# A change to a kernel

A Trainium2 kernel in raw Bass. Each change is traced through the code before it is run; then its result is given, and at the end why.

## The inputs

The reference program's inputs, by name, type and shape:

~~~text
L0_attn_x: float32 [16, 256, 256]
L0_attn_wq_codes: float32 [256, 2048]
L0_attn_wq_scales: float32 [8, 2048]
L0_attn_bq: float32 [2048]
L0_attn_wk_codes: float32 [256, 2048]
L0_attn_wk_scales: float32 [8, 2048]
L0_attn_bk: float32 [2048]
L0_attn_wv_codes: float32 [256, 2048]
L0_attn_wv_scales: float32 [8, 2048]
L0_attn_bv: float32 [2048]
L0_attn_wo_codes: float32 [2048, 256]
L0_attn_wo_scales: float32 [64, 256]
L0_attn_bo: float32 [256]
L0_ffn_gate_weight: float32 [64, 256]
L0_ffn_Wg: float32 [64, 176, 256]
L0_ffn_Wu: float32 [64, 176, 256]
L0_ffn_Wd: float32 [64, 256, 176]
L0_ffn_Sg: float32 [352, 256]
L0_ffn_Su: float32 [352, 256]
L0_ffn_Sd: float32 [256, 352]
~~~

## The kernel

This version passes the check below. Parts that the changes do not touch are left out, as marked.

~~~python
from contextlib import ExitStack
import concourse.bass as bass
from concourse import mybir
F32 = mybir.dt.float32
F16 = mybir.dt.float16
U32 = mybir.dt.uint32
I32 = mybir.dt.int32
ALU = mybir.AluOpType
ACT = mybir.ActivationFunctionType
AX = mybir.AxisListType.X
NP = 8
NH = 16
NI = NP * NH
NU = 2 * NI
D = 256
E = 64
CAP = 96
NST = 8
# ... lines 19 to 26 stand in the diff
FAR = 1.0e6
ROW = D + E + 1
NRING = 18
LATE = 6
INTO = {2: ("U", 18), 8: ("U", 19), 14: ("U", 20), 20: ("D", 6), 26: ("U", 21), 32: ("U", 22), 38: ("U",
        23), 44: ("D", 7)}
INTO.update({46 + 2 * g: ("W", g) for g in range(8)})
NB = 6
ORDER = {
    "pe": ([("S", 0), ("S", -1), ("Q", -2), ("K", -2), ("WO", 4), ("WO", 3), ("V", -6), ("PV", 2), ("PV", 1),
                ("bg", 0)],
# ... lines 38 to 48 left out
def lags(who, name):
    return [lag for part in ORDER[who] for n, lag in part if n == name]
# ... lines 51 to 55 left out
def pe_place(slot, name):
    return slot, [n for n, _ in ORDER["pe"][slot % 2]].index(name)
def slot_work(who, u, work):
    order, part = ORDER[who][u % 2], 0
    for j, (name, lag) in enumerate(order):
# ... lines 61 to 67 left out
        elif name == "bg":
            work[name](u, part, sum(n == "bg" for n, _ in order))
            part += 1
# ... lines 71 to 104 left out
TAIL_ORDER = {
    'pe': ('U0 U1 U2 U3 c34 D0 c37 U4 c40 U5 U6 c73 U7 D1 U8 U9 U10 D2 U11 U12 U13 D3 U14 U15 U16 D4 U17 D5 '
            'c83'),
    'act': ('s0 c16 h0 s1 s2 c33 h1 h2 s3 c35 h3 y0 y1 c38 s4 c43 h4 s5 s6 h5 h6 s7 h7 y2 y3 s8 h8 s9 h9 s10 '
            'h10 y4 y5 s11 h11 s12 h12 s13 h13 y6 y7 s14 h14 s15 h15 s16 h16 y8 y9 s17 h17 y10 y11 c83'),
# ... lines 110 to 112 left out
def tail_work(who, chain, work):
    for name in TAIL_ORDER[who].split():
# ... lines 115 to 119 left out
class Chain:
# ... lines 121 to 123 left out
    def step(self, engine, slot, fn, waits=(), alone=False):
        before = self.n
        self.n += 1
        if self.tail is not None and slot in (self.tail, self.tail + 101):
            slot = self.tail + self.tails
            self.tails += 1
        def run(eng):
            if not alone:
                eng.wait_ge(self.sem, before)
            for s, v in waits:
                eng.wait_ge(s, v)
            fn(eng).then_inc(self.sem, 1)
        self.plan[engine].setdefault(slot, []).append(run)
        return self.n
def build(nc, x, wc, wsc, wo_c, wo_s, bqkv, bo, gateT, sguT, sdT, ewT, ewd, out):
    ctx = ExitStack()
    with ctx:
# ... lines 141 to 144 left out
        bank = [ctx.enter_context(nc.psum_tensor(f"bank{i}", [128, 512], F32)) for i in range(8)]
        bS, bV, bO, bACC, bP0, bP1 = bank[0:2], bank[2], bank[3], bank[4:6], bank[6], bank[7]
# ... lines 147 to 155 left out
        RB = sb("RB", [128, 8192])
# ... lines 157 to 166 left out
        HT = sb("HT", [128, NP, 2, 2, 512], F16)
# ... lines 168 to 171 left out
        ident = sb("ident", [128, 128])
# ... lines 173 to 192 left out
        fST = [Af[:, g * 24:(g + 1) * 24].rearrange("p (t n) -> p t n", t=4) for g in range(NP)]
        fMV = Af[:, 192:256].rearrange("p (t n) -> p t n", t=32)
        fNW = Af[:, 256:384].rearrange("p (k t) -> p k t", k=4)
# ... lines 196 to 201 left out
        gs = sb("gs", [128, 4, 8])
# ... lines 203 to 242 left out
        OUT95 = take(256)
# ... lines 244 to 246 left out
        fin = [a.rearrange("p (k t n) -> p k t n", k=2, t=4) for a in
               [RB[:, k * 2048:(k + 1) * 2048] for k in range(4)] +
               [HTf[:, 0:2048], HTf[:, 2048:4096], Wf[:, 4224:4224 + 2048], Wf[:, 4224 + 2048:4224 + 4096]]]
        x1 = [SCf[:, 0:1024].rearrange("p (t n) -> p t n", t=4), SSf[:, 0:1024].rearrange("p (t n) -> p t n", t=4),
# ... lines 251 to 256 left out
        EG = {b: a[:, 0:704] for b, a in WHOLE.items()}
        ED = {b: a[:, 704:1216] for b, a in WHOLE.items()}
        XNf, Pf = XN[:, :, :].rearrange("p t n -> p (t n)"), P[:, :, :].rearrange("p a n -> p (a n)")
        EG[11], ED[11] = SSf[:, 0:704], XNf[:, 0:512]
        EG[12], ED[12] = Pf[:, 0:704], XNf[:, 512:1024]
        EG[13], ED[13] = flat(PH[:, :, :, :], "p b l n -> p (b l n)")[:, 0:704], flat(O[:, :, :], "p l n -> p (l n)")
        EG[14], ED[14] = flat(PT[:, :, :, :, :, :], "p b l t c q -> p (b l t c q)")[:, 0:704], Af[:, 512:1024]
        assert len(EG) == NRING and at[0] <= 16384 and 5 * 1216 <= LATE * 1024
        W95T = Wf[0:64, 0:4096]
        YL = {g: HTf[:, g * 1024:(g + 1) * 1024].rearrange("p (t n) -> p t n", t=4) for g in range(LATE, NP)}
        wix = sb("wix", [96, NB, 1], U32)
# ... lines 268 to 274 stand in the diff
        s_pt = [sem(f"s_pt{i}") for i in range(2)]
        s_x1 = [sem(f"s_x1{i}") for i in range(2)]
        s_sc = [sem(f"s_sc{i}") for i in range(2)]
        s_ew = [sem(f"s_ew{i}") for i in range(NRING)]
        s_be = [sem(f"s_be{i}") for i in range(NB)]
        s_ya = [sem(f"s_ya{i}") for i in range(2)]
        s_o95 = [sem(f"s_o95{i}") for i in range(4)]
        s_ys = [sem(f"s_ys{i}") for i in range(2)]
        s_fl = [sem(f"s_fl{i}") for i in range(NP)]
        plan = {k: {} for k in ("pe", "act", "dve", "pool", "sp")}
        XC, PO, LC = Chain(s["xc"], plan), Chain(s["po"], plan), Chain(s["lc"], plan)
# ... lines 286 to 288 left out
        def stats(ch, which, at, src, waits=()):
            v, y, a, b = (NW[which][:, k, :] for k in range(4))
            def bn(t):
                return lambda eng: eng.bn_stats(ST[which][:, t, :], src(t))
# ... lines 293 to 296 left out
            def ag(eng):
                for t in range(4):
                    r = eng.bn_aggr(MV[which][:, t, :], ST[which][:, t, :])
# ... lines 300 to 306 left out
            yield ch.step("dve", at("dve"), lambda e: e.tensor_scalar(v, MV[which][:, :, 1], EPS, None, ALU.add))
            yield ch.step("dve", at("dve"), lambda e: e.tensor_scalar(y.bitcast(I32), v.bitcast(I32), -0.5, RSQRT_MAGIC,
                                                                ALU.mult, ALU.add))
            for k in range(3):
                yield ch.step("dve", at("dve"), lambda e: e.tensor_tensor(a, y, y, ALU.mult))
                yield ch.step("dve", at("dve"), lambda e: e.scalar_tensor_tensor(out=b, in0=a, scalar=-0.5, in1=v,
                                                                           op0=ALU.mult, op1=ALU.mult))
                yield ch.step("dve", at("dve"), lambda e: e.scalar_tensor_tensor(out=y, in0=b, scalar=1.5, in1=y,
                                                                           op0=ALU.add, op1=ALU.mult))
        def normal(ch, which, at, dst, src, waits=()):
            y, b = NW[which][:, 1, :], NW[which][:, 3, :]
            yield ch.step("dve", at("dve"), lambda e: e.scalar_tensor_tensor(out=b, in0=MV[which][:, :, 0], scalar=-1.0,
                                                                       in1=y, op0=ALU.mult, op1=ALU.mult))
            def one(t):
                return lambda eng: eng.activation(dst(t), src(t), ACT.Identity, bias=NW[which][:, 3, t:t + 1],
# ... lines 322 to 340 left out
        def turn(ch, slot, at, src, c, dst, waits=(), wr=()):
            def pe(eng):
                for t in range(4):
                    r = eng.transpose(bP1[:, t * 128:(t + 1) * 128], src(t, c), ident[:, :])
                return r
            ch.step("pe", slot, pe, waits)
            ch.step("act", at("act"),
                    lambda e: e.activation(dst(0), bP1[:, :], ACT.Copy, scale=SX), wr)
            n = ch.step("dve", at("dve"),
                        lambda e: e.scalar_tensor_tensor(out=dst(1), in0=bP1[:, :], scalar=SX, in1=dst(0),
                                                         op0=ALU.mult, op1=ALU.subtract))
# ... lines 352 to 354 left out
        def k_read(slot):
            return (s["kl"], sum(i < FIRST["K"] or k_place(i) < pe_place(slot, "bg") for i in range(NI)))
# ... lines 357 to 385 left out
        def w_job(n):
# ... lines 387 to 408 left out
            def scaled(eng):
                eng.wait_ge(s_st[b], 16 * cnt)
                eng.tensor_tensor(SC_[:, b, :], SC_[:, b, :], SS_[:, b, :], ALU.mult).then_inc(s["wm"], 1)
# ... lines 412 to 414 left out
            def low(eng):
                eng.wait_ge(s["wh"], n + 1)
                eng.scalar_tensor_tensor(out=lo, in0=SC_[:, b, :], scalar=SW, in1=hi,
                                         op0=ALU.mult, op1=ALU.subtract).then_inc(s["wl"], 1)
                eng.wait_ge(s["wl"], n + 1)
                if n == 0:
                    eng.tensor_scalar(lowbits, lo.bitcast(U32), NOSIGN, None, ALU.bitwise_and).then_inc(s["lf"], 1)
                else:
                    eng.wait_ge(s["lf"], n)
                    eng.scalar_tensor_tensor(out=lowbits, in0=lo.bitcast(U32), scalar=NOSIGN, in1=lowbits,
                                             op0=ALU.bitwise_and, op1=ALU.bitwise_or).then_inc(s["lf"], 1)
# ... lines 426 to 430 left out
        def flag_jobs():
            def rows(eng):
                eng.wait_ge(s["lf"], 32)
                return eng.tensor_reduce(low1, lowbits, AX, ALU.max)
            LC.step("dve", 25, rows)
            LC.step("pe", 27, lambda e: e.transpose(bP1[0:1, 0:128], low1, ident[:, :]), [k_read(27)])
            n = LC.step("dve", 28, lambda e: e.tensor_reduce(low2, bP1[0:1, 0:128], AX, ALU.max))
# ... lines 438 to 440 left out
        def post_jobs(bp):
            g, base = bp % 4, (bp + 1) * 32
            rt = bp % 2
            last = bp + 1 == NP
# ... lines 445 to 447 left out
            for h in range(2):
                acc_free[(bp, h)] = PO.step(
                    "dve", END - 1 if last and h == 0 else at("dve"),
                    lambda e, h=h: e.scalar_tensor_tensor(out=A[:, 2 * h:2 * h + 2, :],
                                                          in0=bACC[h][:, :].rearrange("p (t n) -> p t n", t=2),
                                                          scalar=1.0 / (SO * SW),
                                                          in1=bo1[:, :].unsqueeze(1).broadcast_to([128, 2, D]),
                                                          op0=ALU.mult, op1=ALU.add),
# ... lines 456 to 459 left out
            for t in range(0, 4, n):
                PO.step(who, at(who), lambda e, t=t, n=n: e.tensor_tensor(
                    X[:, g, t:t + n, :], X[:, g, t:t + n, :], A[:, t:t + n, :], ALU.add), alone=not last and t > 0)
# ... lines 463 to 465 left out
            if bp >= 2:
                w = [(s_sc[rt], 16 * 24 * (bp // 2)), (s["hd"], 32 * (bp - 1))]
# ... lines 468 to 471 left out
            def store(eng, h, n=n):
                eng.wait_ge(s["po"], n)
                if bp and h == 0:
                    eng.wait_ge(s["hd"], 32 * bp)
                eng.dma_start(rows(Hd, h), RT[:, rt, 2 * h:2 * h + 2, 0:D]).then_inc(s["hd"], 16)
            def keep(eng, h, n=n):
                eng.wait_ge(s["po"], n)
# ... lines 479 to 489 left out
            def logits(eng):
                for t in range(4):
                    k = 0
                    for c in range(2):
                        for a, b in ((0, 0), (0, 1), (1, 0)):
                            r = eng.matmul(bP1[:, t * E:(t + 1) * E],
# ... lines 496 to 499 left out
            PO.step("pe", pe_at(2), logits, [k_read(pe_at(2)), (s["c0"], 4)])
            lg = bP1[:, 0:4 * E].rearrange("p (t e) -> p t e", t=4)
            PO.step("dve", at("dve"), lambda e: e.tensor_reduce(gm0[:, :], lg, AX, ALU.max, negate=True))
            PO.step("dve", at("dve"), lambda e: e.tensor_scalar(gm1[:, :], gm0[:, :], 1.0 / (SX * SG), None, ALU.mult))
            def gexp(eng):
                for t in range(4):
                    r = eng.activation(Sx[:, t, :], bP1[:, t * E:(t + 1) * E], ACT.Exp, bias=gm1[:, t:t + 1],
# ... lines 507 to 511 left out
            PO.step("dve", at("dve"), lambda e: e.tensor_tensor(Sx[:, :, :], Sx[:, :, :],
                                                              grec[:, :].unsqueeze(2).broadcast_to([128, 4, E]), ALU.mult))
            PO.step("dve", at("dve"), lambda e: e.tensor_reduce(
                gs[:, :, :], Sx[:, :, :].rearrange("p t (g k) -> p t g k", k=8), AX, ALU.max))
# ... lines 516 to 521 left out
            PO.step("dve", at("dve"), four(lambda e, t: e.max(g8[:, t, :], gs[:, t, :])))
            PO.step("dve", at("dve"), four(lambda e, t: e.max_index(gi[:, t, :], g8[:, t, :], gs[:, t, :])))
# ... lines 524 to 528 left out
            PO.step("dve", at("dve"), lambda e: e.tensor_tensor(
                Tm[:, :, 0:E].rearrange("p t (g k) -> p t g k", k=8),
                Sx[:, :, :].rearrange("p t (g k) -> p t g k", k=8),
                gk[:, :, :].unsqueeze(3).broadcast_to([128, 4, 8, 8]), ALU.mult))
# ... lines 533 to 537 left out
            PO.step("dve", at("dve"), lambda e: e.tensor_tensor(RT[:, rt, :, D:D + E], Tm[:, :, 0:E], M[:, :, :], ALU.mult))
            PO.step("dve", at("dve"), lambda e: e.tensor_copy(RT[:, rt, :, D + E], tid[:, 4 * bp:4 * bp + 4]))
            def pos(eng):
                for t in range(4):
                    o = bP1[:, t * E:(t + 1) * E]
# ... lines 543 to 548 left out
            pp = bP1[:, 0:4 * E].rearrange("p (t e) -> p t e", t=4)
            PO.step("dve", at("dve"), lambda e: e.scalar_tensor_tensor(
                out=W95[:, 4 * bp:4 * bp + 4, :], in0=pp, scalar=CAP - 1.5, in1=RT[:, rt, :, D:D + E],
                op0=ALU.is_ge, op1=ALU.mult))
            PO.step("dve", at("dve"), lambda e: e.scalar_tensor_tensor(
                out=KP[:, :, :], in0=pp, scalar=CAP - 1.5, in1=M[:, :, :], op0=ALU.is_lt, op1=ALU.mult))
            n = PO.step("dve", at("dve"), lambda e: e.scalar_tensor_tensor(
                out=C1[:, :, :], in0=pp, scalar=-float(E), in1=K64[:, :].unsqueeze(1).broadcast_to([128, 4, E]),
                op0=ALU.mult, op1=ALU.add))
            p1_busy[pe_at(3)] = (PO.sem, n)
            PO.step("dve", at("dve"), lambda e: e.tensor_tensor(C1[:, :, :], C1[:, :, :], KP[:, :, :], ALU.mult))
            PO.step("dve", at("dve"), four(lambda e, t: e.max(c8[:, t, :], C1[:, t, :])))
            w = [(s_sc[rt], 16 * 24 * (bp // 2))] if bp >= 2 else []
            n = PO.step("dve", at("dve"), lambda e: e.tensor_scalar(
                ix[:, rt, :, :].rearrange("p t k -> p (t k)"), c8[:, :, :].rearrange("p t k -> p (t k)"),
                -1.0, 8192.0, ALU.mult, ALU.add), w)
            for t in range(4):
                for k in range(6):
                    def scatter(eng, t=t, k=k, n=n):
                        if (bp, t * 6 + k) in REST:
                            eng.wait_ge(s["saf"], REST[bp, t * 6 + k])
                        eng.wait_ge(s["po"], n)
                        eng.wait_ge(s["bi"], 16 * 4)
# ... lines 572 to 576 left out
                    else:
                        place = at("pool")
                        plan["pool"].setdefault(place if place[0] < END else place[0], []).append(scatter)
            PO.step("dve", at("dve"), lambda e: e.tensor_reduce(
                Ms[:, :], M[:, :, :].rearrange("p t e -> p e t"), AX, ALU.add))
            PO.step("dve", at("dve"), lambda e: e.tensor_tensor(MC[:, :], MC[:, :], Ms[:, :], ALU.add))
            PO.step("dve", at("dve"), lambda e: e.scalar_tensor_tensor(
                out=Lt[:, :, :], in0=tid[:, 4 * bp:4 * bp + 4].unsqueeze(2).broadcast_to([128, 4, E]), scalar=1.0,
                in1=M[:, :, :], op0=ALU.add, op1=ALU.mult))
# ... lines 586 to 592 left out
        for bp in range(NP):
            if bp + 1 < NP:
                x_jobs(bp + 1)
            post_jobs(bp)
        A_FREE = a_free[NP - 1]
        LAST = END + 101
        PO.step("dve", LAST, lambda e: e.memset(LB[0:E, D:D + E], 1.0), [(s["wo"], NU)])
        PO.step("dve", LAST, lambda e: e.memset(LB[0:E, D + E:ROW], FAR))
        PO.step("pe", LAST, lambda e: e.transpose(bP1[0:E, 0:128], L[:, :], ident[:, :]))
        PO.step("dve", LAST, lambda e: e.tensor_reduce(lmax[:, :], bP1[0:E, 0:128], AX, ALU.max))
        PO_END = PO.step("dve", LAST, lambda e: e.tensor_scalar(lix[:, :], lmax[:, :], -1.0, 0.0, ALU.add, ALU.max))
        def last_tokens(eng):
            eng.wait_ge(s["po"], PO_END)
            eng.wait_ge(s["hd"], 32 * NP)
            eng.indirect_dma_start(LB[0:E, 0:D], None, Hd, bass.IndirectOffsetOnAxis(ap=lix[:, 0:1], axis=0),
                                   bounds_check=4095, oob_is_err=False).then_inc(s["lb"], 16)
        plan["pool"].setdefault(END + 101, []).append(last_tokens)
        def last_rows(eng):
            eng.wait_ge(s["lb"], 16)
            eng.wait_ge(s["po"], PO_END)
# ... lines 613 to 623 stand in the diff
                f(eng)
        SLOTS = range(0, END)
        def at_place(who, eng):
            return lambda u, j: [f(eng) for f in plan[who].get((u, j), [])]
        def chain_run(who, eng):
            done = [0]
            def run(n):
                for k in range(done[0], n):
                    run_plan(who, eng, END + k)
                done[0] = n
            return run
        GB = ((bS[0], bS[1]), (bV, bO))
# ... lines 636 to 638 left out
        def up_bank(k):
            return GB[k % 2 if k < 3 * LATE else 1]
        block = ctx.enter_context(nc.Block())
        @block.sync
        def _(eng):
# ... lines 644 to 654 left out
            for slot in SLOTS:
                slot_work("sp", slot, work)
                if 24 <= slot < 32 and slot % 2 == 0:
# ... lines 658 to 660 left out
                    eng.dma_start(BUF[n * 1536:(n + 1) * 1536, :].rearrange("(k p) c -> p k c", p=128),
                                  zrow[:, :].unsqueeze(1).broadcast_to([128, 12, ROW])).then_inc(s["bi"], 16)
                if slot == 48:
                    eng.wait_ge(s["wl"], 32)
                    for m in range(2):
                        eng.dma_start(sgf[:, m, :, :], sguT[m].rearrange("(c p) n -> p c n", p=128)
                                      ).then_inc(s["sw"], 16)
                    eng.dma_start(sdf[:, 0:2, :], sdT[0:256, :].rearrange("(j p) n -> p j n", p=128)
                                  ).then_inc(s["sw"], 16)
                    eng.dma_start(sdf[0:96, 2, :], sdT[256:352, :]).then_inc(s["sw"], 16)
                if 32 <= slot < 48 + 2 * (NP - LATE) and slot % 2 == 0:
                    n = (slot - 32) // 2
                    eng.wait_ge(s["S"], slot)
                    if n >= NP:
                        n += LATE - NP
                    eng.dma_start(Y[1 if slot < 48 else 0][n * 512:(n + 1) * 512, :].rearrange("(k p) c -> p k c", p=128),
                                  zrow[:, 0:D].unsqueeze(1).broadcast_to([128, 4, D])).then_inc(s["yi"], 16)
            eng.wait_ge(s["wo"], NU)
            def expert_weights(e):
                b = e % NRING
                if e >= NRING:
                    eng.wait_ge(s["eo"], e - NRING + 1)
                elif b in (7, 8, 9, 16, 17):
                    eng.wait_ge(s["sg"], 3 * (((b - 6 if b < 10 else b - 12) * 1216 - 1) // 1024 + 1))
                eng.dma_start(EG[b], ewT[e]).then_inc(s_ew[b], 16)
                eng.dma_start(ED[b][0:88, :], ewd[e]).then_inc(s_ew[b], 16)
            def expert_rows(e):
                b = e % NB
                if e >= NB:
                    eng.wait_ge(s["eow"], e - NB + 1)
                    eng.wait_ge(s["wix"], e - NB + 1)
# ... lines 692 to 695 left out
            for e in range(3, 7):
                eng.wait_ge(s["saf"], e - 1)
                expert_weights(e)
            eng.wait_ge(s["swl"], 4)
# ... lines 700 to 704 left out
            eng.wait_ge(s["po"], A_FREE)
            for e in range(10, 15):
                eng.wait_ge(s["saf"], e - 5)
# ... lines 708 to 714 left out
            eng.wait_ge(s["dd"], 16)
# ... lines 716 to 722 left out
            for e in range(E):
                if e + NRING < E:
                    expert_weights(e + NRING)
                if e + NB < E:
                    expert_rows(e + NB)
                eng.wait_ge(s["eow"], e + 1)
                eng.dma_start(OUT95[e:e + 1, :], OW[CAP - 1:CAP, e % 4, :]).then_inc(s_o95[e % 4], 16)
                if 55 <= e < 59:
                    g = e - 55
                    eng.wait_ge(s["eo"], 54)
                    eng.dma_start(x1[g], Xd[g * 512:(g + 1) * 512, :].rearrange("(t p) d -> p t d", p=128)
# ... lines 734 to 746 stand in the diff
        @block.gpsimd
        def _(eng):
            cg = [0]
            def c(ins, wait=False):
                ins.then_inc(s["cg"], 1)
                cg[0] += 1
                if wait:
                    eng.wait_ge(s["cg"], cg[0])
            c(eng.memset(ident[:, :], 0.0), True)
            c(eng.affine_select(out=ident[:, :], in_=ident[:, :], compare_op=ALU.not_equal, fill=1.0, base=0,
                                pattern=[[-1, 128]], channel_multiplier=1))
# ... lines 758 to 770 left out
            def norm(w):
                eng.wait_ge(s["r"], w + 1)
                for t in range(2):
                    p = P[:, w % 2, t * 256:(t + 1) * 256]
                    r = eng.tensor_scalar(p, p, rr[:, w % 4, t:t + 1], SP_, ALU.mult, ALU.mult)
# ... lines 776 to 783 left out
            for slot in range(END, END + 102):
                run_plan("pool", eng, slot)
            for k in range(2):
                eng.wait_ge(s_ys[k], 16 * ((LATE + 1 - k) // 2))
            eng.wait_ge(s["yi"], 16 * (2 * NP - LATE))
            for e in range(E):
                eng.wait_ge(s["eow"], e + 1)
                eng.wait_ge(s["wix"], e + 1)
                if e >= 2:
                    eng.wait_ge(s_ya[e % 2], 16 * (e // 2))
# ... lines 794 to 814 stand in the diff
            PASS = ((0, 0), (0, 1), (1, 0))
            def passes(w, low):
                return [p for p in PASS if low or p[w] == 0]
            def proj_qk(i, m, low):
                bp, h = i // NH, i % NH
                bk_ = bP0 if m == 0 else bP1
                eng.wait_ge(s["xc"], xt_ready[bp])
                if bp == 0:
                    eng.wait_ge(s["wl"], w_ready[(m, h // 4, 1)])
                if m == 0:
# ... lines 825 to 836 left out
            def proj_v(j, low):
# ... lines 838 to 844 left out
                for c in range(2):
                    for a, b in passes(1, low):
                        r = eng.matmul(bV[:, :], XT[:, bp % 2, a, c, t * 128:(t + 1) * 128],
# ... lines 848 to 851 left out
            def scores(u):
# ... lines 853 to 858 left out
                for t in range(2):
                    r = eng.matmul(bS[u % 2][:, t * 256:(t + 1) * 256],
# ... lines 861 to 863 left out
            def pv(u):
# ... lines 865 to 871 left out
                for kc in range(2):
                    for a, b in PASS:
                        r = eng.matmul(bO[:, q * 256:(q + 1) * 256],
# ... lines 875 to 878 left out
            def proj_o(u, low):
# ... lines 880 to 883 left out
                if h == 0 and bp:
                    eng.wait_ge(s["po"], acc_free[(bp - 1, q)])
                eng.wait_ge(s["ol"], i + 1)
                n = len(passes(1, low))
                for t in range(2):
                    for k, (a, b) in enumerate(passes(1, low)):
                        r = eng.matmul(bACC[q][:, t * 256:(t + 1) * 256], O[:, a, q * 256 + t * 128:q * 256 + (t + 1) * 128],
                                       W[:, 3, b, h * 256:(h + 1) * 256], start=(h == 0 and t == 0 and k == 0),
                                       stop=(h == NH - 1 and k == n - 1), skip_group_check=True)
# ... lines 893 to 907 left out
            eng.wait_ge(s["lc"], LOW_READY)
# ... lines 909 to 913 left out
            def shared_up(k):
                g, j = divmod(k, 3)
                M_ = MT[j]
                if k == 0:
                    eng.wait_ge(s["swl"], 4)
# ... lines 919 to 922 left out
                if k >= 2:
                    eng.wait_ge(s["saf"], k if k >= 3 * LATE else k - 1)
                if j == 0:
                    eng.wait_ge(s["po"], ht_ready[g])
# ... lines 927 to 933 left out
                r.then_inc(s["sg"], 1)
            def shared_down(g):
                eng.wait_ge(s["sal"], 3 * (g + 1))
                for t in range(4):
                    if t % 2 == 0:
                        if g == 0:
                            eng.wait_ge(s["po"], acc_free[(NP - 1, t // 2)])
                        else:
                            eng.wait_ge(s["sy"], 2 * (g - 1) + t // 2 + 1)
                    q = 0
                    for j in range(3):
                        for a, b in PASS:
                            r = eng.matmul(bACC[t // 2][:, t % 2 * 256:(t % 2 + 1) * 256],
# ... lines 947 to 949 left out
                    r.then_inc(s["sdn"], 1)
            def w95_turn(g):
                if g == 0:
                    eng.wait_ge(s["sy"], 2 * NP)
                    eng.wait_ge(s["po"], PO_END)
                if g >= 2:
                    eng.wait_ge(s["wtc"], g - 1)
                for t in range(4):
                    r = eng.transpose(bACC[g % 2][0:E, t * 128:(t + 1) * 128], W95[:, 4 * g + t, :], ident[:, :])
                r.then_inc(s["wt"], 1)
            pe_piece = {"U": shared_up, "D": shared_down, "W": w95_turn}
            tail_work("pe", chain_run("pe", eng), pe_piece)
            def e_turn(e):
                b = e % NB
                eng.wait_ge(s_be[b], 16 * (e // NB + 1))
                if e >= 1:
                    eng.wait_ge(s["ebt"], e)
                for c in range(2):
                    r = eng.transpose(bP0[:, c * CAP:(c + 1) * CAP],
                                      BE[0:CAP, b, c * 128:(c + 1) * 128], ident[0:CAP, 0:CAP])
                r.then_inc(s["et"], 1)
            def e_up(e):
                b = e % NRING
                eng.wait_ge(s_ew[b], 32 * (e // NRING + 1))
                eng.wait_ge(s["ebt"], e + 1)
                if e >= 2:
                    eng.wait_ge(s["eac"], e - 1)
                else:
                    eng.wait_ge(s["saf"], 3 * LATE)
                for m in range(2):
                    for j in range(2):
                        for c in range(2):
                            o = (m * 2 + c) * 176 + j * 88
                            r = eng.matmul(bS[e % 2][0:88, (m * 2 + j) * CAP:(m * 2 + j + 1) * CAP],
                                           EG[b][:, o:o + 88], BT[:, e % 2, c * CAP:(c + 1) * CAP],
                                           start=(c == 0), stop=(c == 1))
                r.then_inc(s["eg"], 1)
            def e_down(e):
                b = e % NRING
                eng.wait_ge(s["eac"], e + 1)
                if e >= 1:
                    eng.wait_ge(s["eow"], e)
                else:
                    eng.wait_ge(s["po"], PO_END)
                for j in range(2):
                    r = eng.matmul(bP1[0:CAP, 0:256], ac2[0:88, e % 2, j, :],
                                   ED[b][0:88, j * 256:(j + 1) * 256], start=(j == 0), stop=(j == 1))
                r.then_inc(s["eo"], 1)
            for e in range(E + 2):
                if e < E:
                    e_turn(e)
                if 0 <= e - 1 < E:
                    e_up(e - 1)
                if 0 <= e - 2 < E:
                    e_down(e - 2)
# ... lines 1005 to 1035 stand in the diff
                h = i % NH
                eng.wait_ge(s["q"], i + 1)
                if i >= 2:
                    eng.wait_ge(s["S"], 2 * i - 2)
                if i == 0:
                    eng.wait_ge(s["c0"], 2)
                eng.activation(QK[:, i % 2, 0, :], bP0[:, :], ACT.Identity, bias=bqk[:, 0, h:h + 1],
                               scale=SCALE / (SX * SW)).then_inc(s["ql"], 1)
            def v_high(j):
                eng.wait_ge(s["v"], j + 1)
                if j >= 8:
                    eng.wait_ge(s["pv"], 8 * (j // 4 - 1))
                eng.activation(V[:, j // 4 % 2, 0, j % 4, :], bV[:, :], ACT.Copy, scale=SV / (SX * SW)
# ... lines 1049 to 1054 left out
            def o_high(i):
# ... lines 1056 to 1059 left out
                eng.activation(O[:, 0, :], bO[:, :], ACT.Identity, bias=bqk[:, 2, h:h + 1]
                               ).then_inc(s["oh"], 1)
            def exp(u):
# ... lines 1063 to 1065 left out
                for t in range(2):
                    r = eng.activation(P[:, u % 2, t * 256:(t + 1) * 256], bS[u % 2][:, t * 256:(t + 1) * 256],
                                       ACT.Exp, bias=nm0[:, u % 4, t:t + 1],
# ... lines 1069 to 1078 left out
            def shared_high(n):
                hi, f = SHARED[n][0], SHARED[n][2]
                if n == 0:
                    eng.wait_ge(s["sw"], 16 * 4)
                    eng.wait_ge(s["q"], NI)
                eng.activation(hi, f, ACT.Copy, scale=SG).then_inc(s["swh"], 1)
# ... lines 1085 to 1088 left out
            def act_silu(k):
                g, j = divmod(k, 3)
                eng.wait_ge(s["sg"], k + 1)
                if k >= 2:
                    eng.wait_ge(s["saf"], k - 1)
                eng.activation(sl[0:MT[j], k % 2, :], up_bank(k)[0][0:MT[j], :], ACT.Silu, scale=1.0 / (SX * SG)
                               ).then_inc(s["ssl"], 1)
            def act_high(k):
                g, j = divmod(k, 3)
                eng.wait_ge(s["saf"], k + 1)
                if g >= 2:
                    eng.wait_ge(s["sdn"], 4 * (g - 1))
                eng.activation(ah[0:MT[j], g % 2, 0, j, :], af[0:MT[j], k % 2, :], ACT.Copy).then_inc(s["sah"], 1)
            def act_down(n):
                g, h = divmod(n, 2)
                eng.wait_ge(s["sdn"], 4 * g + 2 * h + 2)
                if 2 <= g < LATE:
                    eng.wait_ge(s_ys[g % 2], 16 * (g // 2))
                y = YL[g] if g >= LATE else yst[:, g % 2, :, :]
                eng.activation(y[:, 2 * h:2 * h + 2, :].rearrange("p t n -> p (t n)"), bACC[h][:, :],
                               ACT.Copy, scale=1.0 / (SA * SG)).then_inc(s["sy"], 1)
                if h and g < LATE:
                    eng.wait_ge(s["sy"], 2 * (g + 1))
# ... lines 1112 to 1114 left out
            def w95_out(g):
                eng.wait_ge(s["wt"], g + 1)
                eng.activation(W95T[:, g * 512:(g + 1) * 512], bACC[g % 2][0:E, :], ACT.Copy).then_inc(s["wtc"], 1)
            def e_silu(e):
                eng.wait_ge(s["eg"], e + 1)
                if e >= 2:
                    eng.wait_ge(s["eac"], e - 1)
                eng.activation(sl2[0:88, e % 2, :], bS[e % 2][0:88, 0:192], ACT.Silu).then_inc(s["esl"], 1)
            def e_out(e):
                eng.wait_ge(s["eo"], e + 1)
# ... lines 1125 to 1127 left out
                eng.activation(OW[0:CAP, e % 4, :], bP1[0:CAP, 0:256], ACT.Copy,
                               scale=BE[0:CAP, e % NB, D + e:D + e + 1]).then_inc(s["eow"], 1)
            for e in range(E + 2):
                if 0 <= e - 1 < E:
                    e_silu(e - 1)
                if 0 <= e - 2 < E:
                    e_out(e - 2)
                if e - 1 in INTO and INTO[e - 1][0] == "U":
                    act_high(INTO[e - 1][1])
                if e in INTO:
                    what, n = INTO[e]
                    if what == "U":
                        act_silu(n)
                    elif what == "D":
                        act_down(2 * n)
# ... lines 1143 to 1156 stand in the diff
            eng.tensor_scalar(bqk[:, 0, :], bqk[:, 0, :], SCALE, None, ALU.mult).then_inc(s["c0"], 1)
            eng.tensor_scalar(bqk[:, 2, :], bqk[:, 2, :], SO, None, ALU.mult).then_inc(s["c0"], 1)
            run_plan("dve", eng, PRO)
            def k_out(i):
                h = i % NH
                eng.wait_ge(s["k"], i + 1)
                if i >= 2:
                    eng.wait_ge(s["S"], 2 * i - 2)
                eng.tensor_scalar(QK[:, i % 2, 1, :], bP1[:, :], 1.0 / (SX * SW), bqk[:, 1, h:h + 1],
                                  ALU.mult, ALU.add).then_inc(s["kl"], 1)
            def v_low(j):
                eng.wait_ge(s["vh"], j + 1)
                eng.scalar_tensor_tensor(out=V[:, j // 4 % 2, 1, j % 4, :], in0=bV[:, :], scalar=SV / (SX * SW),
                                         in1=V[:, j // 4 % 2, 0, j % 4, :], op0=ALU.mult, op1=ALU.subtract
# ... lines 1171 to 1176 left out
            eng.tensor_scalar(gT[:, 0, :, :], gTf[:, :, :], SG, None, ALU.mult).then_inc(s["c0"], 1)
            eng.wait_ge(s["c0"], 3)
            eng.scalar_tensor_tensor(out=gT[:, 1, :, :], in0=gTf[:, :, :], scalar=SG, in1=gT[:, 0, :, :],
                                     op0=ALU.mult, op1=ALU.subtract).then_inc(s["c0"], 1)
# ... lines 1181 to 1183 left out
            def row_max(u):
                eng.wait_ge(s["S"], u + 1)
                eng.tensor_reduce(nm0[:, u % 4, :], bS[u % 2][:, :].rearrange("p (t k) -> p t k", t=2), AX,
                                  ALU.max, negate=True).then_inc(s["mx"], 1)
            def o_low(i):
                h = i % NH
                eng.wait_ge(s["oh"], i + 1)
                eng.scalar_tensor_tensor(out=O[:, 1, :], in0=bO[:, :], scalar=bqk[:, 2, h:h + 1],
                                         in1=O[:, 0, :], op0=ALU.add, op1=ALU.subtract
# ... lines 1193 to 1196 left out
            def shared_low(n):
                hi, lo, f = SHARED[n]
                eng.wait_ge(s["swh"], n + 1)
                eng.scalar_tensor_tensor(out=lo, in0=f, scalar=SG, in1=hi, op0=ALU.mult, op1=ALU.subtract
                                         ).then_inc(s["swl"], 1)
# ... lines 1202 to 1205 left out
            def dve_af(k):
                j = k % 3
                if k >= 2:
                    eng.wait_ge(s["sal"], k - 1)
                eng.wait_ge(s["ssl"], k + 1)
                eng.scalar_tensor_tensor(out=af[0:MT[j], k % 2, :], in0=up_bank(k)[1][0:MT[j], :],
                                         scalar=SA / (SX * SG), in1=sl[0:MT[j], k % 2, :],
                                         op0=ALU.mult, op1=ALU.mult).then_inc(s["saf"], 1)
            def dve_low(k):
                g, j = divmod(k, 3)
                eng.wait_ge(s["sah"], k + 1)
                eng.tensor_tensor(ah[0:MT[j], g % 2, 1, j, :], af[0:MT[j], k % 2, :],
                                  ah[0:MT[j], g % 2, 0, j, :], ALU.subtract).then_inc(s["sal"], 1)
            tail_work("dve", chain_run("dve", eng), {"a": dve_af, "l": dve_low})
            def e_rows(e):
                eng.wait_ge(s["et"], e + 1)
                if e >= 2:
                    eng.wait_ge(s["eg"], e - 1)
                eng.tensor_copy(BT[:, e % 2, :], bP0[:, 0:192]).then_inc(s["ebt"], 1)
                if e >= NB:
                    eng.wait_ge(s_ya[e % 2], 16 * ((e - NB) // 2 + 1))
                eng.tensor_copy(wix[:, e % NB, :], BE[0:CAP, e % NB, ROW - 1:ROW]).then_inc(s["wix"], 1)
            def e_act(e):
                eng.wait_ge(s["esl"], e + 1)
                if e >= 2:
                    eng.wait_ge(s["eo"], e - 1)
                eng.tensor_tensor(ac2[0:88, e % 2, :, :].rearrange("p j n -> p (j n)"), bS[e % 2][0:88, 192:384],
                                  sl2[0:88, e % 2, :], ALU.mult).then_inc(s["eac"], 1)
            for e in range(E + 1):
                if e < E:
                    e_rows(e)
                if e >= 1:
                    e_act(e - 1)
                if e - 1 in INTO and INTO[e - 1][0] == "U":
                    dve_low(INTO[e - 1][1])
                if e in INTO and INTO[e][0] == "U":
                    dve_af(INTO[e][1])
            fd = [0]
            def step(ins):
# ... lines 1245 to 1282 stand in the diff
    from concourse import mybir as _mybir
    from concourse.bass_utils import run_bass_kernel_spmd as _run
    g = {k: _np.asarray(v) for k, v in inputs.items()}
    at = lambda n: g["L0_attn_" + n]
    ff = lambda n: g["L0_ffn_" + n]
    gu = _np.stack([ff("Wg"), ff("Wu")], 1)
    arrays = {
        "in_x": at("x").reshape(4096, 256),
        "in_wc": _np.stack([at("wq_codes"), at("wk_codes"), at("wv_codes")]),
        "in_ws": _np.repeat(_np.stack([at("wq_scales"), at("wk_scales"), at("wv_scales")]), 32, axis=1),
        "in_oc": at("wo_codes"),
# ... lines 1294 to 1310 left out
~~~

## The check

Each version is built for the chip and then run in the instruction-level simulator with its race detector on. The run must end, and the outputs must be finite and agree with the reference within bounds. A version can fail by a data race, a semaphore race, a deadlock, NaN or inf, wrong values, a read of memory that it has not written, or a refusal by the build. The simulator fills memory that was never written with NaN and refuses most reads of bytes that still belong to an earlier tile.

## Change 1, to the kernel above

~~~diff
--- before.py
+++ after.py
@@ -19,8 +19,14 @@
 SCALE = 128.0 ** -0.5
 SX, SW, SV, SP_, SO = 4.0, 4.0, 2.0, 64.0, 128.0
 SG, SA = 64.0, 64.0
-BATCH = ((0, 1), (2, 3), (4, 5), (6,), (7,))
-POOL_LAST = "s0 s1 s2 s3 x0 s4 x1 s5 x2 x3 s6 s7 x4 x5 x6 x7"
+GROUPS = (6, 7, 0, 1, 2, 3, 4, 5)
+BATCH = ((0, 1), (2, 3, 4), (5, 6, 7), (8, 9, 10), (11, 12, 13), (14, 15))
+MIXED = (13, 15)
+PLAIN = [i for i in range(16) if i not in MIXED]
+AHEAD = 4
+POOL_LAST = ("s0 s1 s2 s3 s4 s5 s6 s7 x0 s8 x1 s9 x2 s10 x3 s11 x4 s12 x5 s13 x6 s14 x7 s15 "
+             "x8 x9 x10 x11 x12 x14").split()
+DVE_LAST = "b0 b1 b2 b3 b4 b5 v13 v15".split()
 EPS = 1e-5
 RSQRT_MAGIC = float(0x5F3759DF)
 NOSIGN = 0x7FFF7FFF
@@ -268,7 +274,7 @@
         lmax = sb("lmax", [64, 1])
         lix = sb("lix", [64, 1], U32)
         names = ("c0 cg cd gt S e r pn ph pl pv oh ol wo q ql k kl v vh vl xc po wm wh wl "
-                 "lf lc xr fo hd bi yi dd lb sw swh swl sg ssl saf sah sal sdn sy et ebt eg esl eac eo eow wix wt wtc fa fp fd fs fn fx fy").split()
+                 "lf lc xr fo hd bi yi dd lb sw swh swl sg ssl saf sah sal sdn sy et ebt eg esl eac eo eow wix wt wtc fa fp fd fs fn fb fx fy").split()
         s = {n: sem(f"s_{n}") for n in names + ["mx"]}
         s_x = [sem(f"s_x{i}") for i in range(4)]
         s_st = [sem(f"s_st{i}") for i in range(NST)]
@@ -613,11 +619,16 @@
             eng.wait_ge(s["bi"], 16 * 4)
             eng.dma_start(BUF[(CAP - 1) * E:CAP * E, :], LB[0:E, :]).then_inc(s["dd"], 16)
         plan["sp"].setdefault(END + 101, []).append(last_rows)
-        LB_ = ((bACC[0], bACC[1]), (bV, bO), (bS[0], bS[1]), (bP0, bP1))
+        LB_ = (bACC[0], bACC[1], bV, bO, bS[0], bS[1], bP1)
+        NL = len(LB_)
+        root = bP0[:, 0:64].rearrange("p (k t) -> p k t", k=2)
+        MV_ = bP0[:, 128:192].rearrange("p (t n) -> p t n", n=2)
         def half(a, h):
             return a[:, 2 * h:2 * h + 2, :].rearrange("p t n -> p (t n)")
-        def batch_of(g):
-            return [g in b for b in BATCH].index(True)
+        def batch_of(i):
+            return [i in b for b in BATCH].index(True)
+        def place(i):
+            return GROUPS[i // 2], i % 2
         def run_plan(who, eng, slot, k=0, n=1):
             fs = plan[who].get(slot, [])
             for f in fs[len(fs) * k // n:len(fs) * (k + 1) // n]:
@@ -734,13 +745,14 @@
                                   ).then_inc(s["xr"], 16)
             for k in range(2):
                 eng.wait_ge(s_ya[k], 16 * 32)
-            for g in range(NP):
+            for g in GROUPS:
                 for k in range(2):
                     eng.dma_start(fin[g][:, k, :, :], Y[k][g * 512:(g + 1) * 512, :].rearrange(
                         "(t p) d -> p t d", p=128)).then_inc(s_fl[g], 16)
-            for g in range(NP):
-                eng.wait_ge(s["fx"], g + 1)
-                eng.wait_ge(s["fy"], g + 1)
+            for n, g in enumerate(GROUPS):
+                eng.wait_ge(s["fx"], sum(1 for i in PLAIN if i < 2 * n + 2))
+                if any(i < 2 * n + 2 for i in MIXED):
+                    eng.wait_ge(s["fy"], sum(1 for i in MIXED if i < 2 * n + 2))
                 eng.dma_start(out[g * 512:(g + 1) * 512, :].rearrange("(t p) d -> p t d", p=128), fin[g][:, 0, :, :]
                               ).then_inc(s["fo"], 16)
             eng.wait_ge(s["fo"], 16 * NP)
@@ -794,21 +806,22 @@
                 eng.indirect_dma_start(Y[e % 2], bass.IndirectOffsetOnAxis(ap=wix[:, e % NB, :], axis=0),
                                        OW[0:CAP, e % 4, :], None, bounds_check=4095, oob_is_err=False,
                                        compute_op=ALU.add).then_inc(s_ya[e % 2], 16)
-            def last_sum(g):
+            def last_sum(i):
+                g, h = place(i)
                 f = fin[g]
                 eng.wait_ge(s_fl[g], 32)
-                for h in range(2):
-                    r = eng.tensor_tensor(half(f[:, 0], h), half(f[:, 0], h), half(f[:, 1], h), ALU.add)
-                r.then_inc(s["fa"], 1)
-            def last_x1(g):
-                f = fin[g]
-                eng.wait_ge(s["fn"], 2 * g + 1)
+                eng.tensor_tensor(half(f[:, 0], h), half(f[:, 0], h), half(f[:, 1], h), ALU.add
+                                  ).then_inc(s["fa"], 1)
+            def last_x1(i):
+                g, h = place(i)
+                f = half(fin[g][:, 0], h)
+                eng.wait_ge(s["fn"], PLAIN.index(i) + 1)
                 if g < 4:
                     eng.wait_ge(s["xr"], 64)
                 else:
                     eng.wait_ge(s["po"], PO_END)
-                eng.tensor_tensor(half(f[:, 0], 0), half(f[:, 0], 0), half(x1[g], 0), ALU.add).then_inc(s["fx"], 1)
-            for name in POOL_LAST.split():
+                eng.tensor_tensor(f, f, half(x1[g], h), ALU.add).then_inc(s["fx"], 1)
+            for name in POOL_LAST:
                 (last_sum if name[0] == "s" else last_x1)(int(name[1:]))
         @block.tensor
         def _(eng):
@@ -1005,31 +1018,36 @@
                 if e in INTO:
                     pe_piece[INTO[e][0]](INTO[e][1])
             eng.wait_ge(s["wtc"], NP)
+            def last_part(i, part):
+                g, h = place(i)
+                if i >= NL and part != "sum" and (part == "yl" or g < LATE):
+                    if i - NL in MIXED:
+                        eng.wait_ge(s["fy"], MIXED.index(i - NL) + 1)
+                    else:
+                        eng.wait_ge(s["fn"], PLAIN.index(i - NL) + 1)
+                if part == "sum":
+                    eng.wait_ge(s["fa"], i + 1)
+                for t in range(2):
+                    n = 4 * g + 2 * h + t
+                    lhs, rhs = {"yl": lambda: (ident[:, :], YL[g][:, 2 * h + t, :]),
+                                "over": lambda: (W95T[:, n * 128:(n + 1) * 128], OUT95[0:E, :]),
+                                "sum": lambda: (ident[:, :], fin[g][:, 0, 2 * h + t, :])}[part]()
+                    r = eng.matmul(LB_[i % NL][:, t * 256:(t + 1) * 256], lhs, rhs,
+                                   start=(t == 0 and (part == "yl" or part == "over" and g < LATE)),
+                                   stop=(t == 1 and part == "sum"), skip_group_check=True)
+                if part == "sum":
+                    r.then_inc(s["fp"], 1)
+            LATER = [i for i in range(2 * NP) if place(i)[0] >= LATE]
+            for i in LATER:
+                last_part(i, "yl")
             for k in range(4):
                 eng.wait_ge(s_o95[k], 16 * E // 4)
-            def last_over(g):
-                if g >= 4:
-                    eng.wait_ge(s["fn"], 2 * (g - 4) + 2)
-                for t in range(4):
-                    eng.matmul(LB_[g % 4][t // 2][:, t % 2 * 256:(t % 2 + 1) * 256],
-                               W95T[:, (4 * g + t) * 128:(4 * g + t + 1) * 128], OUT95[0:E, :],
-                               start=(t % 2 == 0), stop=False, skip_group_check=True)
-                if g >= LATE:
-                    for t in range(4):
-                        eng.matmul(LB_[g % 4][t // 2][:, t % 2 * 256:(t % 2 + 1) * 256], ident[:, :],
-                                   YL[g][:, t, :], start=False, stop=False, skip_group_check=True)
-            def last_add(g):
-                eng.wait_ge(s["fa"], g + 1)
-                for t in range(4):
-                    r = eng.matmul(LB_[g % 4][t // 2][:, t % 2 * 256:(t % 2 + 1) * 256], ident[:, :],
-                                   fin[g][:, 0, t, :], start=False, stop=(t % 2 == 1), skip_group_check=True)
-                r.then_inc(s["fp"], 1)
-            for g in range(4):
-                last_over(g)
-            for g in range(NP):
-                if g >= 4:
-                    last_over(g)
-                last_add(g)
+            for i in range(AHEAD):
+                last_part(i, "over")
+            for i in range(2 * NP):
+                last_part(i, "sum")
+                if i + AHEAD < 2 * NP:
+                    last_part(i + AHEAD, "over")
         @block.scalar
         def _(eng):
             def q_out(i):
@@ -1143,14 +1161,22 @@
                         act_down(2 * n + 1)
                     else:
                         w95_out(n)
-            for g in range(NP):
-                eng.wait_ge(s["fs"], batch_of(g) + 1)
-                for h in range(2):
-                    for t in (2 * h, 2 * h + 1):
-                        c = 4 * g + t
-                        r = eng.activation(fin[g][:, 0, t, :], LB_[g % 4][h][:, t % 2 * 256:(t % 2 + 1) * 256],
+            for i in range(2 * NP):
+                g, h = place(i)
+                eng.wait_ge(s["fs"], batch_of(i) + 1)
+                if i in MIXED:
+                    if g < 4:
+                        eng.wait_ge(s["xr"], 64)
+                    else:
+                        eng.wait_ge(s["po"], PO_END)
+                for t in range(2):
+                    c, k = 2 * i + t, 2 * h + t
+                    if i in MIXED:
+                        r = eng.activation(x1[g][:, k, :], x1[g][:, k, :], ACT.Identity, bias=fNW[:, 3, c:c + 1])
+                    else:
+                        r = eng.activation(fin[g][:, 0, k, :], LB_[i % NL][:, t * 256:(t + 1) * 256],
                                            ACT.Identity, bias=fNW[:, 3, c:c + 1], scale=fNW[:, 1, c:c + 1])
-                    r.then_inc(s["fn"], 1)
+                r.then_inc(s["fb"] if i in MIXED else s["fn"], 1)
         @block.vector
         def _(eng):
             eng.wait_ge(s["cd"], 16 * 2)
@@ -1245,38 +1271,37 @@
                 ins.then_inc(s["fd"], 1)
                 fd[0] += 1
                 eng.wait_ge(s["fd"], fd[0])
-            def last_stats(gs):
-                for g in gs:
-                    eng.wait_ge(s["fp"], g + 1)
-                    for t in range(4):
-                        r = eng.bn_stats(fST[g][:, t, :], LB_[g % 4][t // 2][:, t % 2 * 256:(t % 2 + 1) * 256])
+            def last_stats(n):
+                for i in BATCH[n]:
+                    eng.wait_ge(s["fp"], i + 1)
+                    for t in range(2):
+                        r = eng.bn_stats(fST[i // 2][:, i % 2 * 2 + t, :], LB_[i % NL][:, t * 256:(t + 1) * 256])
                 step(r)
-                c0, c1 = 4 * gs[0], 4 * gs[-1] + 4
+                c0, c1 = 2 * BATCH[n][0], 2 * BATCH[n][-1] + 2
                 for c in range(c0, c1):
-                    r = eng.bn_aggr(fMV[:, c, :], fST[c // 4][:, c % 4, :])
+                    r = eng.bn_aggr(MV_[:, c, :], fST[c // 4][:, c % 4, :])
                 step(r)
-                v, y, a, b = (fNW[:, k, c0:c1] for k in range(4))
-                step(eng.tensor_scalar(v, fMV[:, c0:c1, 1], EPS, None, ALU.add))
+                v, b = (root[:, k, c0:c1] for k in range(2))
+                y, bias = fNW[:, 1, c0:c1], fNW[:, 3, c0:c1]
+                step(eng.tensor_scalar(v, MV_[:, c0:c1, 1], EPS, None, ALU.add))
                 step(eng.tensor_scalar(y.bitcast(I32), v.bitcast(I32), -0.5, RSQRT_MAGIC, ALU.mult, ALU.add))
                 for k in range(3):
-                    step(eng.tensor_tensor(a, y, y, ALU.mult))
-                    step(eng.scalar_tensor_tensor(out=b, in0=a, scalar=-0.5, in1=v, op0=ALU.mult, op1=ALU.mult))
+                    step(eng.tensor_tensor(b, v, y, ALU.mult))
+                    step(eng.scalar_tensor_tensor(out=b, in0=b, scalar=-0.5, in1=y, op0=ALU.mult, op1=ALU.mult))
                     step(eng.scalar_tensor_tensor(out=y, in0=b, scalar=1.5, in1=y, op0=ALU.add, op1=ALU.mult))
-                eng.scalar_tensor_tensor(out=b, in0=fMV[:, c0:c1, 0], scalar=-1.0, in1=y, op0=ALU.mult, op1=ALU.mult
+                eng.scalar_tensor_tensor(out=bias, in0=MV_[:, c0:c1, 0], scalar=-1.0, in1=y, op0=ALU.mult, op1=ALU.mult
                                          ).then_inc(s["fs"], 1)
-            def last_x1(g):
-                f = fin[g]
-                eng.wait_ge(s["fn"], 2 * g + 2)
-                if g < 4:
-                    eng.wait_ge(s["xr"], 64)
-                eng.tensor_tensor(half(f[:, 0], 1), half(f[:, 0], 1), half(x1[g], 1), ALU.add).then_inc(s["fy"], 1)
-            for n, gs in enumerate(BATCH):
-                last_stats(gs)
-                if n:
-                    for g in BATCH[n - 1]:
-                        last_x1(g)
-            for g in BATCH[-1]:
-                last_x1(g)
+            def last_mixed(i):
+                g, h = place(i)
+                eng.wait_ge(s["fb"], MIXED.index(i) + 1)
+                for t in range(2):
+                    c, k = 2 * i + t, 2 * h + t
+                    r = eng.scalar_tensor_tensor(out=fin[g][:, 0, k, :], in0=LB_[i % NL][:, t * 256:(t + 1) * 256],
+                                                 scalar=fNW[:, 1, c:c + 1], in1=x1[g][:, k, :],
+                                                 op0=ALU.mult, op1=ALU.add)
+                r.then_inc(s["fy"], 1)
+            for name in DVE_LAST:
+                (last_stats if name[0] == "b" else last_mixed)(int(name[1:]))
 def kernel(**inputs):
     import numpy as _np
     import concourse.bacc as _bacc
~~~

### Trace

1. The diff, hunk by hunk.
- Constants: `GROUPS`, six `BATCH` tuples of half-groups, `MIXED`, `PLAIN`, `AHEAD`, and new pool and vector orders.
- Names: semaphore `fb`.
- Banks: `LB_` becomes seven single banks; `root` and `MV_` are views of `bP0`; `batch_of` changes and `place` is new.
- Sync: loads and stores follow `GROUPS`, with new `fx`/`fy` counts.
- Pool: `last_sum`/`last_x1` work per half.
- PE: `last_part` with yl, over and sum.
- ACT: per-half normalisation, plus an in-place `x1` bias for 13 and 15 on `fb`.
- DVE: statistics in PSUM, a Newton loop without `a`, `last_mixed` on `fy`.

2. Names and counts. `place` is also assigned in `post_jobs` (`place = at("pool")`), but that is a local of that function, so the new build-level function does not disturb it. `fb` is in `names`. The named semaphores come to 64 and the printed arrays to about 58, under the 256 on the core, of which some are reserved.

3. Index maps. Half i is group `GROUPS[i // 2]`, half i%2: i=0..3 are groups 6,6,7,7; i=4 is group 0; i=13 is (4,1); i=15 is (5,1). Statistics go to `fST[i // 2][:, i % 2 * 2 + t]`. The aggregate reads `fST[c // 4][:, c % 4]` with c=2i+t, the same cell. Batch ranges are c=0:4, 4:10, 10:16, 16:22, 22:28, 28:32, which cover 32 columns with no gap. ACT and `last_mixed` use c=2i+t for `fNW` and k=2h+t for data. These agree.

4. Could the early yl matmuls overwrite banks still being read? i=0..3 use bACC[0], bACC[1], bV, bO. bACC was last read by `w95_out`, closed by `eng.wait_ge(s["wtc"], NP)`. bV and bO last held `up_bank(23)`. `shared_down(7)` waits `sal` 24, and `sal` follows `sah`, which follows `saf`, which follows `ssl`. Both readers are therefore behind PE. `YL` data: `w95_turn(0)` waits `sy` 16, so both late groups are written.

5. First uses of bS and bP1. over(4) and over(5) write bS[0] and bS[1]; `e_down(63)` waited `eac` 64, which covers the reads by `e_silu` and `e_act`. over(6) writes bP1, last read by `e_out(63)`. PE's own waits on `eow` reach only 63. However, `s_o95[k]` at 256 for every k requires the sync DMA of e=63, issued after `eow` 64. That wait stands before every over, so the bP1 read is finished.

6. Does anything else touch bP0 while DVE keeps `MV_` and `root` there? PE's last write is `e_turn(63)`, and DVE's copy of it precedes. b0 waits `fp` 2, which hangs on `fa`, then `s_fl`, then `s_ya`, then `eow` 64, long after `ebt` 64. No entry of `LB_` is bP0, and the ACT tail never reads it. `root` is columns 0:64 and `MV_` is 128:192, disjoint and inside the 512-column bank.

7. Operand rules on DVE. The Trainium skill's PSUM page says a VectorE instruction may take at most one tensor input from PSUM, the second reading as zeros. `tensor_tensor(b, v, y)` has v in PSUM and y in SBUF. The next has b in PSUM and y in SBUF. The y update has b in PSUM; the bias has `MV_` in PSUM and y in SBUF; `last_mixed` has the bank in PSUM and `x1` in SBUF. One each. Outputs into PSUM are fp32, a 4-byte dtype, as that page requires. `bn_aggr` writing PSUM is not named separately there, but it is an fp32 VectorE write.

8. Arithmetic. b=v·y, then b=-0.5·b·y, then y=(b+1.5)·y, the same Newton step. Each is inside `step`, which waits `fd`, so no result is read stale. Bias is -mean·y. For mixed halves: ACT forms x1+bias, DVE forms bank·y + that, which is the same value as normalise then add.

9. Accumulation flags. For i=0..3 yl starts at t=0, clearing the whole bank's bits; t=1 overwrites clear bits; over and sum add. For i≥4 over starts at t=0. One half owns one bank, so no other group's start clears its sum.

10. Bank reuse: over(i) for i≥7.
- over(7), after sum(3), waits `fn` 1. ACT needs `fs` 1, DVE needs `fp` 2, and sum(1) is already issued.
- over(9), after sum(5), waits `fn` 3: batch 1 needs `fp` 5.
- over(12), after sum(8), waits `fn` 6: batch 2 needs `fp` 8.
- over(15), after sum(11), waits `fn` 9: batch 3 needs `fp` 11.

No wait needs a later sum. `fn` follows `fs`, which follows the statistics reads, so both DVE and ACT have left the bank. i-7 is at most 8, so the mixed branch is never entered and the banks of 13 (bP1) and 15 (bACC[1]) are never overwritten.

11. Pool for deadlock. x0 stands after s7 and needs only `fp` 2. s8 follows x0. x5 stands after s12 and needs batch 2 (`fp` 8); x7 before s15 needs the same batch. x8 onward come after s15, so `fa` reaches 16 unaided and sum(15) can run. b0..b5 precede v13 and v15; ACT posts `fb` 1 after `fs` 5 and `fb` 2 after `fs` 6. No cycle appears.

12. SBUF hazards. `fin` is written by ACT after `fs`, which implies the PE sum has read it. `last_x1` waits the exact `PLAIN` rank in `fn`, posted in i order. `last_mixed` writes `fin` after b4 or b5, so `fp` was waited. ACT's new write is `x1[g][:, 2:4]` for g=4,5. Pool reads only half 0 of these (x12, x14). Is any earlier reader open? ACT waits `PO_END`, the end of the chain. The definition of `x1[4]` onward is left out, so its exact bytes cannot be checked further.

13. Output DMA. n=0 waits `fx` 2; n=6 waits `fx` 13 (0..12) and `fy` 1; n=7 waits `fx` 14 and `fy` 2. Pool posts in ascending i, so each count names the right halves. Each count has a single incrementing engine.

14. Bank collisions at the end: v13 reads bP1 while ACT may read bank 0 for i=14; v15 reads bACC[1], and ACT for 15 touches only SBUF. DVE's statistics on later halves are in banks different from those ACT drains, by step 10.

15. Weighing. No fault has followed from the printed lines. The riskiest new access is over(6) into bP1 against `e_out(63)`, closed by the `s_o95` waits; next is ACT's in-place `x1` write, closed by `PO_END` and the disjoint half. The forecast is a pass, with remaining doubt in the unseen `x1` lines and in `bn_aggr` into PSUM.

Verdict before the run: it passes the check (chance of passing: 86 in 100).

### Result

The version passed the check. It also gave the right result on a Trainium2 chip.

## Why change 1 passed

A near version failed with a data race:

~~~text
RaceCondition: Single-core race (core 0)
READ(RB) without proper synchronization with prior op WRITE(RB) which is Pool instruction #1126, but this READ is only synchronized with Pool instructions through #1125. The current op is SDMA packets on HWDGE queue of SP (qSPDynamicHW) engines 0,1,2,3,4,5,6,7,8,9,10,11,12,13,14,15 (#652 on engine 0).
Prior Instruction I-4379 :  PL TensorTensor wait:S[s_xr]>=64 out=[dt.float32@RB_set+4608:[[8192, 128], [1, 512]]] in=[dt.float32@RB_set+4608:[[8192, 128], [1, 512]], dt.float32@XN_set+512:[[1024, 128], [1, 512]]] op=AluOpType.add  update:S[s_fx]++1
[cut]
~~~

From that version to this one (the hunks that bear on the fault; 5 others are left out):

~~~diff
--- before.py
+++ after.py
@@ -20,9 +20,12 @@
 SX, SW, SV, SP_, SO = 4.0, 4.0, 2.0, 64.0, 128.0
 SG, SA = 64.0, 64.0
-BATCH = ((0, 1), (2, 3), (4, 5), (6,), (7,))
-POOL_LAST = ("s0 s1 s2 s3 s4 s5 s6 s7 s8 s9 x0 x1 x2 x3 s10 s11 s12 s13 s14 s15 x4 x6 x5 x7 x8 x10 x12 x14").split()
-DVE_LAST = "b0 b1 b2 v9 v11 b3 v13 b4 v15".split()
-MIXED = [int(n[1:]) for n in DVE_LAST if n[0] == "v"]
-PLAIN = [h for h in range(2 * 8) if h not in MIXED]
+GROUPS = (6, 7, 0, 1, 2, 3, 4, 5)
+BATCH = ((0, 1), (2, 3, 4), (5, 6, 7), (8, 9, 10), (11, 12, 13), (14, 15))
+MIXED = (13, 15)
+PLAIN = [i for i in range(16) if i not in MIXED]
+AHEAD = 4
+POOL_LAST = ("s0 s1 s2 s3 s4 s5 s6 s7 x0 s8 x1 s9 x2 s10 x3 s11 x4 s12 x5 s13 x6 s14 x7 s15 "
+             "x8 x9 x10 x11 x12 x14").split()
+DVE_LAST = "b0 b1 b2 b3 b4 b5 v13 v15".split()
 EPS = 1e-5
 RSQRT_MAGIC = float(0x5F3759DF)
@@ -740,12 +746,12 @@
             for k in range(2):
                 eng.wait_ge(s_ya[k], 16 * 32)
-            for g in range(NP):
+            for g in GROUPS:
                 for k in range(2):
                     eng.dma_start(fin[g][:, k, :, :], Y[k][g * 512:(g + 1) * 512, :].rearrange(
                         "(t p) d -> p t d", p=128)).then_inc(s_fl[g], 16)
-            for g in range(NP):
-                eng.wait_ge(s["fx"], sum(1 for h in PLAIN if h < 2 * g + 2))
-                if any(h < 2 * g + 2 for h in MIXED):
-                    eng.wait_ge(s["fy"], sum(1 for h in MIXED if h < 2 * g + 2))
+            for n, g in enumerate(GROUPS):
+                eng.wait_ge(s["fx"], sum(1 for i in PLAIN if i < 2 * n + 2))
+                if any(i < 2 * n + 2 for i in MIXED):
+                    eng.wait_ge(s["fy"], sum(1 for i in MIXED if i < 2 * n + 2))
                 eng.dma_start(out[g * 512:(g + 1) * 512, :].rearrange("(t p) d -> p t d", p=128), fin[g][:, 0, :, :]
                               ).then_inc(s["fo"], 16)
@@ -801,17 +807,19 @@
                                        OW[0:CAP, e % 4, :], None, bounds_check=4095, oob_is_err=False,
                                        compute_op=ALU.add).then_inc(s_ya[e % 2], 16)
-            def last_sum(h):
-                f = fin[h // 2]
-                eng.wait_ge(s_fl[h // 2], 32)
-                eng.tensor_tensor(half(f[:, 0], h % 2), half(f[:, 0], h % 2), half(f[:, 1], h % 2), ALU.add
+            def last_sum(i):
+                g, h = place(i)
+                f = fin[g]
+                eng.wait_ge(s_fl[g], 32)
+                eng.tensor_tensor(half(f[:, 0], h), half(f[:, 0], h), half(f[:, 1], h), ALU.add
                                   ).then_inc(s["fa"], 1)
-            def last_x1(h):
-                f = half(fin[h // 2][:, 0], h % 2)
-                eng.wait_ge(s["fn"], PLAIN.index(h) + 1)
-                if h < 8:
+            def last_x1(i):
+                g, h = place(i)
+                f = half(fin[g][:, 0], h)
+                eng.wait_ge(s["fn"], PLAIN.index(i) + 1)
+                if g < 4:
                     eng.wait_ge(s["xr"], 64)
                 else:
                     eng.wait_ge(s["po"], PO_END)
-                eng.tensor_tensor(f, f, half(x1[h // 2], h % 2), ALU.add).then_inc(s["fx"], 1)
+                eng.tensor_tensor(f, f, half(x1[g], h), ALU.add).then_inc(s["fx"], 1)
             for name in POOL_LAST:
                 (last_sum if name[0] == "s" else last_x1)(int(name[1:]))
~~~

The easiest place to break is the link between a count and a half-group. The output DMA waits `eng.wait_ge(s["fx"], sum(1 for i in PLAIN if i < 2 * n + 2))`, a bare number. It names the right halves only if the first increments of `fx`, up to that number, come from exactly the plain halves below `2 * n + 2`; posting in `PLAIN` order guarantees this. Here `POOL_LAST` runs its x entries 0 to 12, then 14, which is exactly `PLAIN`. At n=2 the wait is 6, met by x0 to x5.

The near version's list has `x4 x6 x5 x7`. Its group 2 also waits for 6, but the sixth increment comes from x6, while half 5 is still to be added. The message fits exactly. The prior write is at `RB_set+4608`, which is `fin[2]` at 4096 plus 512, its second half, with input `XN_set+512`. The DMA was synchronized through Pool #1125 (x6) and not #1126 (x5).

The rule, from the code and the message, is that where one engine's compute instructions alone raise the semaphore, by 1 each, a counted wait covers the first n increments in posting order. The regrouping in `GROUPS` keeps it, because the stores and `PLAIN` both count positions i. The pass on the chip agrees.

The trace in hindsight. The forecast was right. Step 13 decided it: "Pool posts in ascending i, so each count names the right halves", which is exactly what the near version lacked. Its counts recount correctly: 2 at n=0, 13 and 1 at n=6, 14 and 2 at n=7. Step 15 ranked `bP1` and the in-place `x1` write as riskiest, while the near run broke at the `fx` count. Step 12 rested on left-out `x1` definitions. Step 7 left `bn_aggr` into PSUM as an inference; the pass in the simulator and the right result on the chip settle both for this kernel.

To carry over. When a consumer waits for a count computed from a list of work items, compare the producer's posting order with that list item by item, especially where a hand-written order string swaps neighbours across a consumer's boundary.
